# A change to a kernel

A Trainium2 kernel in raw Bass. Each change is traced through the code before it is run; then its result is given, and at the end why.

## The inputs

The reference program's inputs, by name, type and shape:

~~~text
x: float32 [32, 64, 256]
cond_64: float32 [32, 64]
mask_BxS_bf1: bool [32, 64]
L0_cond_g_norm: float32 [256]
L0_cond_Wq: float32 [256, 1024]
L0_cond_Wkv: float32 [256, 128]
L0_cond_q_scale: float32 [64]
L0_cond_k_scale: float32 [64]
L0_cond_null_attn_bias: float32 [16]
L0_cond_w0: float32 [1, 256]
L0_cond_b0: float32 [256]
L0_cond_g0: float32 [256]
L0_cond_w1: float32 [256, 256]
L0_cond_b1: float32 [256]
L0_cond_g1: float32 [256]
L0_cond_w2: float32 [256, 16]
L0_cond_b2: float32 [16]
L0_cond_Wout: float32 [1024, 256]
L0_cond_g_out: float32 [256]
L0_attn_Wq: float32 [256, 256]
L0_attn_Wk: float32 [256, 256]
L0_attn_Wv: float32 [256, 256]
L0_attn_Wo: float32 [256, 256]
L0_attn_decay_logit: float32 []
L0_attn_out_scale: float32 []
L0_cond2_wt: float32 [8, 256]
L0_cond2_wg: float32 [8, 64]
L0_cond2_w_gate: float32 [8, 256, 128]
L0_cond2_w_up: float32 [8, 256, 128]
L0_cond2_w_down: float32 [8, 128, 256]
L0_cond2_sw_gate: float32 [256, 256]
L0_cond2_sw_up: float32 [256, 256]
L0_cond2_sw_down: float32 [256, 256]
L0_ffn_W1: float32 [256, 1024]
L0_ffn_b1: float32 [1024]
L0_ffn_W2: float32 [1024, 256]
L0_ffn_b2: float32 [256]
~~~

## The kernel

This version passes the check below. Parts that the changes do not touch are left out, as marked.

~~~python
import concourse.bass as bass
from concourse import mybir
from contextlib import ExitStack
F32 = mybir.dt.float32
F32R = mybir.dt.float32r
U32 = mybir.dt.uint32
I32 = mybir.dt.int32
U8 = mybir.dt.uint8
ALU = mybir.AluOpType
ACT = mybir.ActivationFunctionType
AX_X = mybir.AxisListType.X
P = 128
B, S, D = (32, 64, 256)
T = B * S
NT = T // P
KD = D // P
H, DH = (16, 64)
HP = H // 2
NK = S + 1
# ... lines 20 to 27 left out
INTER = 1024
FB = INTER // P
G = 4
GT = T // G
TG = GT // P
SB = GT // S
BATCHES = ((0, 4), (4, 8), (12, 4))
# ... lines 35 to 39 left out
USED = SLOTS - 1
FULL = 16
FULL_PAIRS = FULL // 2
PHASES = ((0, FULL), (FULL, SLOTS))
ROWS = E * CAP + E * P
XQ = 4
ZPARTS = 4
# ... lines 47 to 52 stand in the diff
    with ctx:
        def sb(name, shape, dt=F32, scope=ctx):
            return scope.enter_context(nc.sbuf_tensor(name, shape, dt))
        xs = sb('xs', [P, NT, D])
# ... lines 57 to 61 left out
        b1c, wgT, condT = late[:, 0:FB], late[0:DH, FB:FB + E], late[0:DH, FB + E:FB + E + B]
# ... lines 63 to 70 left out
        rmask = [sb(f'rmask{b}', [P, E, n + 1]) for b, (t0, n) in enumerate(BATCHES)]
        ohs = [sb(f'ohs{b}', [P, E, n + 1], F32R) for b, (t0, n) in enumerate(BATCHES)]
        cs = [sb(f'cs{b}', [P, E, n + 1], F32R) for b, (t0, n) in enumerate(BATCHES)]
# ... lines 74 to 76 left out
        yrow = sb('yrow', [P, NT, 2], U32)
# ... lines 78 to 91 left out
        with ExitStack() as first:
# ... lines 93 to 103 left out
            bias = s1('bias', [P, H, NK])
# ... lines 105 to 179 left out
        yg = sb('yg', [P, 2, 2, TG, D])
# ... lines 181 to 190 left out
        w2_h = sb('w2_h', [P, FB, D], F32R)
# ... lines 192 to 217 left out
        w2_l = sb('w2_l', [P, FB, D], F32R)
        with ExitStack() as dense:
            fstage = sb('fstage', [P, 2, 2 * BANK], scope=dense)
        yT_h = sb('yT_h', [P, KD, GT], F32R)
        yT_l = sb('yT_l', [P, KD, GT], F32R)
# ... lines 223 to 226 left out
        hw = sb('hw', [P, 2, GT])
        hh = sb('hh', [P, 2, GT], F32R)
        hl = sb('hl', [P, 2, GT], F32R)
# ... lines 230 to 232 left out
        bank = [ctx.enter_context(nc.psum_tensor(f'bank{i}', [P, BANK], F32)) for i in range(8)]
        xdram = nc.dram_tensor('slot_x', (ROWS, D), F32, kind='Internal')
        ydram = nc.dram_tensor('slot_y', (USED * P, D), F32, kind='Internal')
        rel_dram = nc.dram_tensor('rel_scratch', (H, S, S), F32, kind='Internal')
        sems = {}
        for n in '''ld_x0 ld_x1 ld_x2 ld_rows ld_qkv ld_q2 ld_out0 ld_out1 ld_att ld_w1 ld_w2 ld_cols ld_nulls ld_mask ld_late st_rel ld_bias ld_u ld_f st_out
# ... lines 239 to 246 left out
                    f_h f_l b2_h b2_hl x1T_t x1T_h x1T_l f2_c lg_t lgs ra
                    ohs rank_t pos tab st_zero st_x st_xl ld_xq0 ld_xq1 ld_xq2 ld_xq3 st_y0 st_y1 ld_g0 ld_g1 ld_g2 ld_g3
                    bx_t bxh bxl bgu_t bg ba bh bht_t bhh bhl bdn_t by
                    gate_t up_t gs lk hw hh hl down_t p ym yv yT_t yT_h yT_l f1_t fr fh fl f2_t obuf'''.split():
# ... lines 251 to 255 left out
        def due(count):
            return max(count, 0) if isinstance(count, int) else count
# ... lines 258 to 267 left out
        X_GROUPS = ((0, 2), (2, 4), (4, 8), (8, 12), (12, NT))
# ... lines 269 to 287 left out
        def pipeline(e, body, after={}):
# ... lines 289 to 298 left out
        def logits_at(g):
            return bank[1][:, g * TG * 2 * E:(g + 1) * TG * 2 * E]
        def ranks_at(b):
            t0, n = BATCHES[b]
            return bank[1][:, BANK // 2 + t0 * E:BANK // 2 + (t0 + n) * E].rearrange('p (e t) -> p e t', t=n)
# ... lines 304 to 309 left out
            return bank[(2, 6, 4, 6, 4, 0, 6, 4)[n]]
        def up_bank(n):
            return bank[(3, 7, 5, 7, 5, 1, 7, 5)[n]]
        def rows_bank(g, k):
# ... lines 314 to 319 stand in the diff
            return bank[3 + s % 2]
        def hidden_turned(s):
            return bank[5][:, s % 2 * 2 * P:(s % 2 + 1) * 2 * P]
        def at_tile(t3, i):
            if isinstance(i, int):
                return t3[:, i, :]
            return t3[:, bass.ds(i, 1), :].rearrange('p o d -> p (o d)')
        def at_col(t2, i):
            return t2[:, i:i + 1] if isinstance(i, int) else t2[:, bass.ds(i, 1)]
        def split_passes(e, dst, stat, mov, start, stop, **kw):
            e.matmul(dst, stat[0], mov[0], start=start, stop=False, **kw)
            e.matmul(dst, stat[0], mov[1], start=False, stop=False, **kw)
            return e.matmul(dst, stat[1], mov[0], start=False, stop=stop, **kw)
# ... lines 333 to 335 left out
        NU = G * NS
# ... lines 337 to 339 left out
        def _(e):
# ... lines 341 to 353 left out
            for n in range(2):
                part = slice(n * HP // 2, (n + 1) * HP // 2)
# ... lines 356 to 359 left out
            ladder = bass.AP(tensor=ladder.tensor, offset=ladder.offset, ap=[ladder.ap[0], [-1, S], [1, S]])
# ... lines 361 to 363 left out
            e.dma_start(bias[0:S, :, 0:S], rel_dram.ap().rearrange('h i j -> i h j')).then_inc(sems['ld_bias'], 16)
            for r in range(2):
                e.dma_start(bias[S:P, :, 0:S].rearrange('p (c r) j -> p c r j', r=2)[:, :, 1 - r, :], by_pair[:, :, r, :]).then_inc(sems['ld_bias'], 16)
# ... lines 367 to 383 left out
            for u in range(NS):
                e.wait_ge(sems['unit'], due(u))
                load_unit(gate_s, up_s, down_s, bass.ds(u, 1))
            zero_v = xdram.ap().rearrange('(c q p) d -> c p q d', c=ZPARTS, p=P)
            with e.Fori(0, ZPARTS) as x:
                e.wait_ge(sems['unit'], due(x + NS))
                load_unit(gate_e, up_e, down_e, bass.ds(x, 1))
                e.dma_start(zero_v[bass.ds(x, 1), :, :, :].rearrange('c p q d -> p (c q) d'), zrow[:, :].rearrange('p (o d) -> p o d', o=1).to_broadcast([P, ROWS // P // ZPARTS, D])).then_inc(sems['st_zero'], 16)
            with e.Fori(ZPARTS, E) as x:
                e.wait_ge(sems['unit'], due(x + NS))
                load_unit(gate_e, up_e, down_e, bass.ds(x, 1))
# ... lines 395 to 397 left out
            def load_tile(s, t, row_j):
                e.dma_start(xq[:, s % XQ, t, :], xdram.ap()[bass.ds(row_j, P), :]).then_inc(sems[f'ld_xq{s % XQ}'], 16)
# ... lines 400 to 403 left out
            def store_slots(s):
                e.wait_ge(sems['by'], due(s + 1))
                e.dma_start(ydram.ap()[2 * s * P:(2 * s + len(tiles_of(s))) * P, :].rearrange('(t p) d -> p t d', p=P), yb[:, s % 2, 0:len(tiles_of(s)), :]).then_inc(sems[f'st_y{s % 2}'], 16)
# ... lines 407 to 430 left out
            for g in range(G):
                for c in range(2):
                    e.wait_ge(sems['obuf'], due(2 * g + c + 1))
                    e.dma_start(out_v[:, g * TG + 2 * c:g * TG + 2 * c + 2, :], p_all[:, g * TG + 2 * c:g * TG + 2 * c + 2, :]).then_inc(sems['st_out'], 16)
            e.wait_ge(sems['st_out'], 16 * (2 * G))
        @block.gpsimd
        def _(e):
# ... lines 438 to 502 left out
            def norm_rows(n):
                t0, t1 = X_GROUPS[n]
                e.wait_ge(sems['mvx'], 2 * (n + 1))
                e.tensor_tensor(nmx[:, t0:t1], mvx[:, t0:t1, 0], fixed[:, 1:2].to_broadcast([P, t1 - t0]), ALU.mult)
                e.tensor_tensor(vex[:, t0:t1], mvx[:, t0:t1, 1], fixed[:, 0:1].to_broadcast([P, t1 - t0]), ALU.add).then_inc(sems['ln1_ve'], 1)
                e.wait_ge(sems['ln1_ve'], n + 1)
                e.tensor_tensor(rsx[:, t0:t1], vex[:, t0:t1], half[:, 0:t1 - t0], ALU.pow).then_inc(sems['ln1_rs'], 1)
                e.wait_ge(sems['ln1_rs'], n + 1)
                e.tensor_tensor(nbx[:, t0:t1], nmx[:, t0:t1], rsx[:, t0:t1], ALU.mult).then_inc(sems['ln1_nb'], 1)
            def after_norm0():
# ... lines 513 to 520 left out
                part = slice(0, HP // 2)
                e.tensor_tensor(wout_l[:, part, :], raw_out[:, part, :], wout_h[:, part, :].bitcast(F32), ALU.subtract).then_inc(sems['p_tables'], 1)
                e.wait_ge(sems['p_tables'], upto('p_tables'))
            def after_first_projection():
# ... lines 525 to 528 left out
                e.tensor_copy(bias[:, :, S:NK], nullb.rearrange('p (h o) -> p h o', o=1)).then_inc(sems['pc'], 1)
# ... lines 530 to 551 left out
            def mask_bias(i):
                e.wait_ge(sems['sim'], due(NS4 * i))
                e.tensor_tensor(biasm[:, :, :], bias[:, :, :], (mneg[:, i:i + 1, :] if isinstance(i, int) else mneg[:, bass.ds(i, 1), :]).to_broadcast([P, H, NK]), ALU.add).then_inc(sems['biasm'], 1)
            def split_unit(u):
                e.wait_ge(sems['unit_h'], due(u + 1))
                e.tensor_tensor(at_tile(wu_l, u), stage[:, :], at_tile(wu_h, u).bitcast(F32), ALU.subtract).then_inc(sems['unit'], 1)
            position_norm(0)
            def body(i, par, live, part):
# ... lines 560 to 581 left out
                if live(0):
                    e.wait_ge(sems['mx'], due(i + 1))
                    e.tensor_tensor(sim[:, :, :], sim[:, :, :], mx[:, :].rearrange('p (h o) -> p h o', o=1).to_broadcast([P, H, NK]), ALU.subtract).then_inc(sems['simc'], 1)
# ... lines 585 to 598 left out
            for b, (t0, n) in enumerate(BATCHES):
                e.wait_ge(sems['pos'], due(b + 1))
                for t in range(t0, t0 + n):
                    for r in range(2):
                        e.indirect_dma_start(out=xdram.ap()[:, :], out_offset=bass.IndirectOffsetOnAxis(ap=posi[:, t, r:r + 1], axis=0), in_=xs[:, t, :], in_offset=None).then_inc(sems['st_xl' if b == NB - 1 else 'st_x'], 16)
            def split_dense(c):
                e.wait_ge(sems['f_h'], due(c + 1))
                pick = lambda w1, w2: w1[:, c, :] if c < KD else w2[:, (c - KD) * 4:(c - KD) * 4 + 4, :].rearrange('p k n -> p (k n)')
                e.tensor_tensor(pick(w1_l, w2_l), fstage[:, c % 2, :], pick(w1_h, w2_h).bitcast(F32), ALU.subtract).then_inc(sems['f_l'], 1)
# ... lines 608 to 625 stand in the diff
            e.dma_start(rows[:, :], a['rows']).then_inc(sems['ld_rows'], 16)
            e.dma_start(raw_w1[:, :, :], a['c_w1'].rearrange('(k p) n -> p k n', p=P)).then_inc(sems['ld_w1'], 16)
            e.dma_start(w2p[:, :, :], a['c_w2'].rearrange('(k p) n -> p k n', p=P)).then_inc(sems['ld_w2'], 16)
            e.wait_ge(sems['pc'], 1)
# ... lines 630 to 637 left out
            def qkv_upper(c):
                for k in range(KD):
                    last = e.activation(wqkv_h[:, k, c * QB:(c + 1) * QB], raw_qkv[:, k, c * QB:(c + 1) * QB], ACT.Copy, scale=col(GN + k))
# ... lines 641 to 653 left out
            def wout_upper(n):
                part = slice(n * HP // 2, (n + 1) * HP // 2)
                e.wait_ge(sems[f'ld_out{n}'], 16 * 1)
                e.activation(wout_h[:, part, :], raw_out[:, part, :], ACT.Copy).then_inc(sems['a_wouth'], 1)
            def wvo_upper():
                e.wait_ge(sems['v_fold'], 2 + KD)
                e.activation(wvo_h[:, :, :], wvo_f[:, :, :], ACT.Copy).then_inc(sems['a_tables'], 1)
                e.wait_ge(sems['a_tables'], upto('a_tables'))
            def decay_power():
# ... lines 663 to 666 left out
                e.activation(col(LNA), col(EXA), ACT.Ln, bias=ones[:, 0:1].bitcast(F32)).then_inc(sems['a_decay'], 1)
                e.wait_ge(sems['a_decay'], upto('a_decay'))
                e.activation(col(LND), col(LNA), ACT.Identity, bias=col(MXN), scale=-1.0).then_inc(sems['a_decay'], 1)
# ... lines 670 to 673 left out
            def unit_weights(u):
                e.wait_ge(sems['ld_u'], 48 * (u + 1))
                e.activation(at_tile(wu_h, u), stage[:, :], ACT.Copy).then_inc(sems['unit_h'], 1)
            def wt_upper():
                e.wait_ge(sems['ld_late'], 16 * 2)
                e.activation(wt_h[:, :, :], wt_raw[:, :, :], ACT.Copy).then_inc(sems['a_tables'], 1)
                e.wait_ge(sems['a_tables'], upto('a_tables'))
            def body(i, par, live, part):
                if live(1):
                    e.wait_ge(sems['ln1_nb'], x_groups_for(i + 1 if isinstance(i, int) else i))
                    e.wait_ge(sems['xnT'], due(i + 1))
                    e.activation(xn[:, :], at_tile(xs, i + 1), ACT.Identity, bias=at_col(nbx, i + 1), scale=at_col(rsx, i + 1)).then_inc(sems['xn'], 1)
                at_step(after_xn, i)
                if live(0):
                    e.wait_ge(sems['kT_t'], due(i + 1))
                    e.activation(kh[:, :, 0:S], bank[0][:, 0:P].rearrange('p (b s) -> p b s', b=2), ACT.Copy, scale=col(KQS)).then_inc(sems['kh'], 1)
                    for n, c in enumerate((1, 0)):
                        e.wait_ge(sems['qT_t'], due(2 * i + n + 1))
                        e.activation(qT[:, 4 * c:4 * c + 4, :], bank[4 + c][:, :].rearrange('p (b t) -> p b t', b=4), ACT.Copy).then_inc(sems['qT'], 1)
                if live(1):
                    e.wait_ge(sems['xnT'], due(i + 2))
                    e.wait_ge(sems['qkv'], due(NB3 * (i + 1)))
                    e.activation(xnT_h[:, :, :], bank[0][:, 0:D].rearrange('p (k t) -> p k t', k=KD), ACT.Copy).then_inc(sems['xnT_h'], 1)
                def probabilities_copy():
                    e.wait_ge(sems['av_t'], due(2 * (i - 1)))
                    for c in range(2):
                        e.wait_ge(sems['pT_t'], due(2 * (i - 1) + c + 1))
                        e.activation(pT[:, 4 * c:4 * c + 4, :], bank[4 + c][:, :].rearrange('p (b t) -> p b t', b=4), ACT.Copy).then_inc(sems['pT'], 1)
                if live(-1) and not live(0):
                    probabilities_copy()
                if live(-2):
                    e.wait_ge(sems['ln2_nb'], due(i - 1))
                    e.wait_ge(sems['rt_t'], due(i - 3))
                    e.activation(zn[:, par, :], bank[6][:, 0:D], ACT.Identity, bias=nb2[:, 0:1], scale=rs2[:, 0:1]).then_inc(sems['zn'], 1)
                if live(-3):
                    e.wait_ge(sems['rt_t'], due(i - 2))
                    e.wait_ge(sems['vo_t'], due(i - 3))
                    e.activation(rT_h[:, :, :], bank[7][:, 0:D].rearrange('p (k t) -> p k t', k=KD), ACT.Copy).then_inc(sems['rT_h'], 1)
# ... lines 712 to 714 left out
                def z_copy():
                    e.wait_ge(sems['znT_t'], due(i - 1))
                    e.wait_ge(sems['sc_t'], due(i - 2))
                    e.activation(znT[:, :, :], bank[0][:, 0:D].rearrange('p (k t) -> p k t', k=KD), ACT.Copy).then_inc(sems['znT'], 1)
# ... lines 719 to 730 left out
                if live(1):
                    e.wait_ge(sems['rn'], due(NB3 * (i + 1) + 1))
                    e.wait_ge(sems['kT_t'], due(i + 1))
                    e.activation(kn2[:, :, :], bank[NB3][:, QB - 2 * DH:QB - DH].rearrange('p (o d) -> p o d', o=1).to_broadcast([P, 2, DH]), ACT.Copy, scale=rn[:, H:H + 1]).then_inc(sems['kn2'], 1)
                if live(-1):
                    e.wait_ge(sems['wo_t'], due(i - 1))
                    for b in range(2):
                        e.wait_ge(sems['av_t'], due(2 * (i - 1) + b + 1))
                        e.activation(oT_h[:, :, b * S:(b + 1) * S], bank[6 + b][:, :].rearrange('p (c t) -> p c t', c=HP), ACT.Identity, bias=col(NVC)).then_inc(sems['oT_h'], 1)
# ... lines 740 to 744 left out
                if live(-2):
                    e.wait_ge(sems['uT_t'], due(i - 1))
                    e.activation(uT[:, :, :], bank[5][:, 0:D].rearrange('p (k t) -> p k t', k=KD), ACT.Copy).then_inc(sems['uT'], 1)
                if part is not None and part[1] == 0 and live(0):
                    unit_weights(part[0])
            def split_dense(c):
                e.wait_ge(sems['ld_f'], 16 * (2 if c < KD else 4))
                dst = w1_h[:, c, :] if c < KD else w2_h[:, (c - KD) * 4:(c - KD) * 4 + 4, :].rearrange('p k n -> p (k n)')
                e.activation(dst, fstage[:, c % 2, :], ACT.Copy).then_inc(sems['f_h'], 1)
            def x_upper(g):
                for k in range(KD):
                    e.wait_ge(sems['x1T_t'], due(KD * g + k + 1))
                    e.activation(x_parts(g, k)[0], rows_bank(g, k)[:, :], ACT.Copy).then_inc(sems['x1T_h'], 1)
            def router_exp(b):
                t0, n = BATCHES[b]
                e.wait_ge(sems['lgs'], due(b + 1))
                e.activation(le[:, t0:t0 + n, :], lg[:, t0:t0 + n, :], ACT.Exp, scale=0.5).then_inc(sems['ra'], 1)
            def first_x():
                e.wait_ge(sems['lg_t'], 1)
                e.wait_ge(sems['p_const'], 2)
                e.activation(cg[:, :, 0, :], bank[1][0:2, 0:NT * E].rearrange('p (t e) -> p t e', e=E), ACT.Copy).then_inc(sems['a_tables'], 1)
# ... lines 766 to 768 left out
            def unit_gate(n):
                e.wait_ge(sems['gate_t'], due(n + 1))
                e.wait_ge(sems['lk'], due(n))
                e.activation(gs[:, :], gate_bank(n)[:, :], ACT.Copy, scale=0.01).then_inc(sems['gs'], 1)
            def unit_upper(n):
                e.wait_ge(sems['hw'], due(n + 1))
                if n >= 2:
                    e.wait_ge(sems['down_t'], due(n - 1))
                e.activation(hh[:, n % 2, :], hw[:, n % 2, :], ACT.Copy).then_inc(sems['hh'], 1)
            def shared_out(g):
                e.wait_ge(sems['down_t'], due(NS * (g + 1)))
                for c in range(2):
                    e.activation(p_all[:, g * TG + 2 * c:g * TG + 2 * c + 2, :], bank[2 + c][:, :].rearrange('p (t n) -> p t n', t=2), ACT.Copy).then_inc(sems['p'], 1)
# ... lines 782 to 796 left out
            def slot_x(s):
                e.wait_ge(sems['bx_t'], due(s + 1))
                e.wait_ge(sems['bgu_t'], due(s - 1))
                e.activation(bxT_h[:, s % 2, 0:len(tiles_of(s)), :, :].rearrange('p t k m -> p (t k m)'), turned_bank(s)[:, 0:len(tiles_of(s)) * D], ACT.Copy).then_inc(sems['bxh'], 1)
            def slot_leak(s):
# ... lines 802 to 804 left out
                e.activation(bg[:, 0:n, :], hidden_bank(s)[:, :].rearrange('p (t h m) -> p t h m', t=2, h=2)[:, 0:n, 0, :], ACT.Copy, scale=0.01).then_inc(sems['bg'], 1)
            def slot_h(s):
# ... lines 807 to 809 left out
                e.activation(bhT_h[:, s % 2, 0:n, :], hidden_turned(s).rearrange('p (t m) -> p t m', t=2)[:, 0:n, :], ACT.Copy).then_inc(sems['bhh'], 1)
            def slot_y(s):
# ... lines 812 to 814 left out
                e.activation(yb[:, s % 2, 0:n, :], bank[6 + s % 2][:, :].rearrange('p (t n) -> p t n', t=2)[:, 0:n, :], ACT.Copy).then_inc(sems['by'], 1)
            e.activation(b2hl[:, :], b2r[:, :], ACT.Copy).then_inc(sems['b2_h'], 1)
# ... lines 817 to 833 left out
                if n == 6:
                    shared_out(2)
            shared_out(3)
            def y_upper(g):
# ... lines 838 to 857 stand in the diff
            e.wait_ge(sems['pc'], 5)
            hidden = [bank[5][0:DH, 0:D], bank[7][0:DH, 0:D]]
            def position_stats(n):
                e.wait_ge(sems['t_mlp'], n + 1)
# ... lines 862 to 867 left out
            def position_scale(n):
                e.wait_ge(sems['p_ln'], due(n + 1))
                e.tensor_scalar(h0[:, :], hidden[n], mv[0:DH, 1, 0:1], col(LNR, DH), ALU.subtract, ALU.mult).then_inc(sems['v_hn'], 1)
                e.wait_ge(sems['v_hn'], upto('v_hn'))
            position_stats(0)
            def lower_qkv(c):
                e.wait_ge(sems['a_qkvh'], due(NB3 - c))
                for k in range(KD):
                    cols = slice(c * QB, (c + 1) * QB)
                    last = e.scalar_tensor_tensor(wqkv_l[:, k, cols], raw_qkv[:, k, cols], col(GN + k), wqkv_h[:, k, cols].bitcast(F32), ALU.mult, ALU.subtract)
# ... lines 878 to 927 left out
            def wout_lower():
                e.wait_ge(sems['a_wouth'], 2)
                part = slice(HP // 2, HP)
                e.tensor_tensor(wout_l[:, part, :], raw_out[:, part, :], wout_h[:, part, :].bitcast(F32), ALU.subtract).then_inc(sems['v_lower'], 1)
# ... lines 932 to 941 left out
            def wvo_lower():
                e.wait_ge(sems['a_tables'], 1)
                e.tensor_tensor(wvo_l[:, :, :], wvo_f[:, :, :], wvo_h[:, :, :].bitcast(F32), ALU.subtract).then_inc(sems['v_lower'], 1)
                e.wait_ge(sems['v_lower'], upto('v_lower'))
            def wt_lower():
                e.wait_ge(sems['a_tables'], 2)
                e.tensor_tensor(wt_l[:, :, :], wt_raw[:, :, :], wt_h[:, :, :].bitcast(F32), ALU.subtract).then_inc(sems['v_lower'], 1)
# ... lines 949 to 953 left out
            def row_stats(n):
                t0, t1 = X_GROUPS[n]
                e.wait_ge(sems[('ld_x0', 'ld_x1', 'ld_x1', 'ld_x2', 'ld_x2')[n]], 16 * 1)
                for t in range(t0, t1):
                    last = e.bn_stats(stx[:, t - t0, :], xs[:, t, :])
# ... lines 959 to 961 left out
                for t in range(t0, t1):
                    last = e.bn_aggr(mvx[:, t, :], stx[:, t - t0, :])
# ... lines 964 to 969 left out
            def split_unit(u):
                e.wait_ge(sems['unit_h'], u + 1)
                e.tensor_tensor(at_tile(wu_l, u), stage[:, :], at_tile(wu_h, u).bitcast(F32), ALU.subtract).then_inc(sems['unit'], 1)
            def body(i, par, live, part):
# ... lines 974 to 986 left out
                if live(1):
                    e.wait_ge(sems['xnT_h'], due(i + 2))
                    e.tensor_tensor(xnT_l[:, :, :], bank[0][:, 0:D].rearrange('p (k t) -> p k t', k=KD), xnT_h[:, :, :].bitcast(F32), ALU.subtract).then_inc(sems['xnT_l'], 1)
# ... lines 990 to 1004 left out
                if live(-3):
                    e.wait_ge(sems['rT_h'], due(i - 2))
                    e.tensor_tensor(rT_l[:, :, :], bank[7][:, 0:D].rearrange('p (k t) -> p k t', k=KD), rT_h[:, :, :].bitcast(F32), ALU.subtract).then_inc(sems['rT_l'], 1)
# ... lines 1008 to 1021 left out
                if live(-1):
                    for b in range(2):
                        e.wait_ge(sems['oT_h'], due(2 * (i - 1) + b + 1))
                        e.scalar_tensor_tensor(oT_l[:, :, b * S:(b + 1) * S], bank[6 + b][:, :].rearrange('p (c t) -> p c t', c=HP), col(NVC), oT_h[:, :, b * S:(b + 1) * S].bitcast(F32), ALU.add, ALU.subtract).then_inc(sems['oT_l'], 1)
# ... lines 1026 to 1053 left out
            def x_lower(g):
                for k in range(KD):
                    e.wait_ge(sems['x1T_h'], due(KD * g + k + 1))
                    e.tensor_tensor(x_parts(g, k)[1], rows_bank(g, k)[:, :], x_parts(g, k)[0].bitcast(F32), ALU.subtract).then_inc(sems['x1T_l'], 1)
            def logits_of(b):
                t0, n = BATCHES[b]
                return bank[1][:, t0 * 2 * E:(t0 + n) * 2 * E].rearrange('p (t two e) -> p t e two', two=2, e=E)
# ... lines 1061 to 1065 left out
            def router_logits(b):
                t0, n = BATCHES[b]
                ts = slice(t0, t0 + n)
                e.wait_ge(sems['lg_t'], due(1 + (t0 + n) // TG))
                rlink(e.reduce_sum(lg[:, ts, :], logits_of(b), AX_X))
                rlink(e.reduce_max(lmax[:, ts], lg[:, ts, :], AX_X))
                e.tensor_tensor(lg[:, ts, :], lg[:, ts, :], over_experts(lmax[:, ts], n), ALU.subtract).then_inc(sems['lgs'], 1)
            def router_best(b):
                t0, n = BATCHES[b]
                ts = slice(t0, t0 + n)
# ... lines 1076 to 1080 left out
                for t in range(t0, t0 + n):
# ... lines 1082 to 1084 left out
                for t in range(t0, t0 + n):
                    last = e.max_index(topi[:, t, :], top[:, t, :], score[:, t, :])
                rlink(last)
            def router_marks(b):
                t0, n = BATCHES[b]
                ts = slice(t0, t0 + n)
# ... lines 1091 to 1099 left out
            def router_places(b):
                t0, n = BATCHES[b]
                ts = slice(t0, t0 + n)
# ... lines 1103 to 1116 left out
            def slot_table(phase):
# ... lines 1118 to 1123 left out
                if phase == 1:
                    rlink(e.tensor_tensor(avail[:, :], avail[:, :], own[:, 0, :], ALU.subtract))
# ... lines 1126 to 1129 left out
                words = slice(lo // WORD, hi // WORD)
                rlink(e.reduce_sum(slot_w[:, words], slot_d[:, 0:n].rearrange('p (w n) -> p w n', n=WORD), AX_X))
                e.tensor_copy(tab_w[0:1, words], slot_w[:, words]).then_inc(sems['tab'], 1)
            def slot_rows(phase):
                lo, hi = PHASES[phase]
                n = hi - lo
                rlink(e.tensor_tensor(own[:, phase, :], ends[:, phase, 1:E + 1], ends[:, phase, 0:E], ALU.subtract))
                rlink(e.tensor_scalar(skip[:, :], own[:, phase, :], -1.0, float(CAP // P), ALU.mult, ALU.add))
                if phase == 1:
                    rlink(e.tensor_tensor(skip[:, 0:E - 1], skip[:, 0:E - 1], own[:, 0, 1:E], ALU.add))
                    rlink(e.tensor_tensor(skip[:, 0:E - 1], skip[:, 0:E - 1], own[:, 0, 0:E - 1], ALU.subtract))
# ... lines 1141 to 1148 left out
            def row_shift():
                rlink(e.scalar_tensor_tensor(from_row[:, :], iota_e[:, :], float(CAP // P), own[:, 0, :], ALU.mult, ALU.add))
                rlink(e.scalar_tensor_tensor(shift[:, 0, :], iota_e[:, :], -float(CAP // P), ends[:, 0, 0:E], ALU.mult, ALU.add))
                rlink(e.scalar_tensor_tensor(shift[:, 1, :], ends[:, 1, 0:E], float(FULL), ends[:, 0, 1:E + 1], ALU.add, ALU.subtract))
# ... lines 1153 to 1156 left out
            def row_table():
                rlink(e.tensor_tensor(rprod[:, :, :, :], oh[:, :, :, :], rk[:, :, :].rearrange('p e (t o) -> p t o e', o=1).to_broadcast([P, NT, 2, E]), ALU.mult))
                rlink(e.reduce_sum(posf[:, :, :], rprod[:, :, :, :], AX_X))
                e.tensor_copy(yrow[:, :, :], posf[:, :, :]).then_inc(sems['tab'], 1)
            def unit_leak(n):
                e.wait_ge(sems['gs'], due(n + 1))
                e.wait_ge(sems['hw'], due(n))
                if n == 0:
                    e.wait_ge(sems['av_t'], 2 * NT)
                e.scalar_tensor_tensor(lk[:, :], gate_bank(n)[:, :], 1.0, gs[:, :], ALU.mult, ALU.max).then_inc(sems['lk'], 1)
            def unit_product(n):
                e.wait_ge(sems['lk'], due(n + 1))
                e.wait_ge(sems['up_t'], due(n + 1))
                if n >= 2:
                    e.wait_ge(sems['hl'], due(n - 1))
                    e.wait_ge(sems['hh'], due(n - 1))
                elif n == 0:
                    e.wait_ge(sems['wo_t'], NT)
                e.tensor_tensor(hw[:, n % 2, :], lk[:, :], up_bank(n)[:, :], ALU.mult).then_inc(sems['hw'], 1)
            def unit_lower(n):
                e.wait_ge(sems['hh'], due(n + 1))
                e.tensor_tensor(hl[:, n % 2, :], hw[:, n % 2, :], hh[:, n % 2, :].bitcast(F32), ALU.subtract).then_inc(sems['hl'], 1)
            pipeline(e, body, {-2: after_first_stats})
            router_places(1)
            unit_leak(0)
            unit_product(0)
            x_lower(3)
            unit_leak(1)
# ... lines 1185 to 1191 left out
            unit_leak(2)
# ... lines 1193 to 1196 left out
            unit_leak(3)
            unit_product(3)
            unit_lower(3)
            unit_leak(4)
            unit_product(4)
            unit_lower(4)
            def second_bias():
                e.wait_ge(sems['b2_h'], 1)
                rlink(e.tensor_tensor(b2r[:, :], b2r[:, :], b2hl[:, :].bitcast(F32), ALU.subtract))
                rlink(e.tensor_scalar(b2hl[:, :], b2hl[:, :].bitcast(F32), ident[0:2, 0:1], None, ALU.mult))
                e.scalar_tensor_tensor(b2hl[:, :], b2r[:, :], ident[0:2, 1:2], b2hl[:, :].bitcast(F32), ALU.mult, ALU.add).then_inc(sems['b2_hl'], 1)
            def slot_xl(s):
                e.wait_ge(sems['bxh'], due(s + 1))
                n = len(tiles_of(s))
                e.tensor_tensor(bxT_l[:, s % 2, 0:n, :, :].rearrange('p t k m -> p (t k m)'), turned_bank(s)[:, 0:n * D], bxT_h[:, s % 2, 0:n, :, :].rearrange('p t k m -> p (t k m)').bitcast(F32), ALU.subtract).then_inc(sems['bxl'], 1)
# ... lines 1212 to 1220 left out
            def slot_hl(s):
                e.wait_ge(sems['bhh'], due(s + 1))
                n = len(tiles_of(s))
                e.tensor_tensor(bhT_l[:, s % 2, 0:n, :], hidden_turned(s).rearrange('p (t m) -> p t m', t=2)[:, 0:n, :], bhT_h[:, s % 2, 0:n, :].bitcast(F32), ALU.subtract).then_inc(sems['bhl'], 1)
            slot_xl(0)
            for s in range(PAIRS2):
# ... lines 1227 to 1238 left out
                    row_table()
                elif s == 11:
                    router_weights()
                elif s == 12:
# ... lines 1243 to 1285 stand in the diff
            e.wait_ge(sems['pc'], 5)
            e.wait_ge(sems['ld_rows'], 16 * 1)
            e.matmul(bank[5][0:DH, 0:D], posrow[:, 0:DH], rows[:, 0:D], start=True, stop=True).then_inc(sems['t_mlp'], 1)
            def run_in(b, n):
# ... lines 1290 to 1345 left out
            def body(i, par, live, part):
# ... lines 1347 to 1391 left out
                def score(r, c):
                    dst, lo = score_place(r, c)
                    for b in range(2):
                        head = slice((r ^ b) * DH, ((r ^ b) + 1) * DH)
# ... lines 1396 to 1440 left out
                if live(1):
                    e.wait_ge(sems['xnT_l'], due(i + 2))
                    e.wait_ge(sems['sim'], due(NS4 * (i + 1)))
                    for m, c in enumerate(BANKS3):
# ... lines 1445 to 1447 left out
                        for k in range(KD):
                            last = split_passes(e, bank[1 + c][:, 0:QB], (xnT_h[:, k, :], xnT_l[:, k, :]), (wqkv_h[:, k, c * QB:(c + 1) * QB], wqkv_l[:, k, c * QB:(c + 1) * QB]), k == 0, k == KD - 1)
# ... lines 1450 to 1456 left out
                if live(-1):
                    if not live(1):
                        before_av()
                    for q in range(2):
                        rows = slice(q * S, (q + 1) * S)
# ... lines 1462 to 1468 left out
                if live(-3):
                    if not live(-1):
                        e.wait_ge(sems['rT_l'], due(i - 2))
                    for k in range(KD):
                        last = split_passes(e, bank[4][:, 0:D], (rT_h[:, k, :], rT_l[:, k, :]), (wvo_h[:, k, :], wvo_l[:, k, :]), k == 0, k == KD - 1)
# ... lines 1474 to 1480 left out
            def x_transpose(g):
                e.wait_ge(sems['x1T_l'], due(KD * g))
                for k in range(KD):
                    for t in range(TG):
                        last = e.transpose(rows_bank(g, k)[:, t * P:(t + 1) * P], xs[:, g * TG + t, k * P:(k + 1) * P], ident[:, :])
                    last.then_inc(sems['x1T_t'], 1)
            def logits(g):
# ... lines 1488 to 1491 left out
                elif g == G - 1:
                    e.wait_ge(sems['pos'], 2)
                e.matmul(logits_at(g), pair_of[:, :], cg[:, g * TG:(g + 1) * TG, :, :], start=True, stop=False, skip_group_check=True)
                for t in range(TG):
# ... lines 1496 to 1509 left out
            def into_hidden(n, offset, dst, name, parts=range(KD)):
                g, u = divmod(n, NS)
                for k in parts:
                    w = slice(offset + k * M, offset + (k + 1) * M)
                    last = split_passes(e, dst[:, :], (wu_h[:, u, w], wu_l[:, u, w]), x_parts(g, k), k == 0, k == KD - 1)
                if KD - 1 in parts:
                    last.then_inc(sems[name], 1)
            def gate(n):
                if n == 0:
                    e.wait_ge(sems['unit'], NS)
                    e.wait_ge(sems['x1T_l'], KD * (G - 1))
                elif n == 2:
                    e.wait_ge(sems['x1T_l'], KD * G)
# ... lines 1523 to 1527 left out
            def up(n, parts=range(KD)):
                if n in (3, 4):
                    e.wait_ge(sems['hw'], n - 1)
# ... lines 1531 to 1533 left out
            def down(n):
                g, u = divmod(n, NS)
                e.wait_ge(sems['hl'], due(n + 1))
                e.wait_ge(sems['p'], due(2 * g))
                e.wait_ge(sems['hw'], 1)
                for t in range(TG):
                    dst = bank[2 + t // 2][:, t % 2 * D:(t % 2 + 1) * D]
                    token = slice(t * P, (t + 1) * P)
                    upper_passes(e, dst, (wu_h[:, u, 2 * D:3 * D], wu_l[:, u, 2 * D:3 * D]), hh[:, n % 2, token], u == 0 and t % 2 == 0, skip_group_check=True)
                    last = e.matmul(dst, hl[:, n % 2, token], wu_h[:, u, 2 * D:3 * D], start=False, stop=u == NS - 1, skip_group_check=True)
# ... lines 1544 to 1584 left out
            def slot_weights(w, u, k):
                return w[:, bass.ds(u, 1), 0:2 * D].rearrange('p o (h k m) -> p (o h) k m', h=2, k=KD)[:, :, k, :]
            def slot_down(w, u):
                return w[:, bass.ds(u, 1), 2 * D:3 * D].rearrange('p o n -> p (o n)')
# ... lines 1589 to 1595 left out
            def slot_gate_up(s):
                e.wait_ge(sems['bxl'], due(s + 1))
                e.wait_ge(sems['bh'], due(s - 1))
                for t in tiles_of(s):
                    u = slot_unit(2 * s + t)
                    dst = hidden_bank(s)[:, t * D:(t + 1) * D]
                    for k in range(KD):
                        last = split_passes(e, dst, (bxT_h[:, s % 2, t, k, :], bxT_l[:, s % 2, t, k, :]), (slot_weights(wu_h, u, k), slot_weights(wu_l, u, k)), k == 0, k == KD - 1)
# ... lines 1604 to 1610 left out
            def slot_down_project(s):
                e.wait_ge(sems['bhl'], due(s + 1))
                e.wait_ge(sems['by'], due(s - 1))
                for t in tiles_of(s):
                    u = slot_unit(2 * s + t)
                    last = split_passes(e, bank[6 + s % 2][:, t * D:(t + 1) * D], (bhT_h[:, s % 2, t, :], bhT_l[:, s % 2, t, :]), (slot_down(wu_h, u), slot_down(wu_l, u)), True, True)
# ... lines 1617 to 1619 left out
            e.wait_ge(sems['hw'], EARLY)
# ... lines 1621 to 1636 left out
            slot_down_project(PAIRS2 - 1)
            down(4)
            gate(6)
            up(6)
# ... lines 1641 to 1698 stand in the diff
_SHORT = {'x': 'x', 'cond': 'cond_64', 'mask': 'mask_BxS_bf1', 'c_g_norm': 'L0_cond_g_norm', 'c_Wq': 'L0_cond_Wq', 'c_Wkv': 'L0_cond_Wkv', 'c_q_scale': 'L0_cond_q_scale', 'c_k_scale': 'L0_cond_k_scale', 'c_nullb': 'L0_cond_null_attn_bias', 'c_w0': 'L0_cond_w0', 'c_b0': 'L0_cond_b0', 'c_g0': 'L0_cond_g0', 'c_w1': 'L0_cond_w1', 'c_b1': 'L0_cond_b1', 'c_g1': 'L0_cond_g1', 'c_w2': 'L0_cond_w2', 'c_b2': 'L0_cond_b2', 'c_Wout': 'L0_cond_Wout', 'c_g_out': 'L0_cond_g_out', 't_Wq': 'L0_attn_Wq', 't_Wk': 'L0_attn_Wk', 't_Wv': 'L0_attn_Wv', 't_Wo': 'L0_attn_Wo', 't_decay': 'L0_attn_decay_logit', 't_oscale': 'L0_attn_out_scale', 'm_wt': 'L0_cond2_wt', 'm_wg': 'L0_cond2_wg', 'm_wgate': 'L0_cond2_w_gate', 'm_wup': 'L0_cond2_w_up', 'm_wdown': 'L0_cond2_w_down', 'm_sg': 'L0_cond2_sw_gate', 'm_su': 'L0_cond2_sw_up', 'm_sd': 'L0_cond2_sw_down', 'f_W1': 'L0_ffn_W1', 'f_b1': 'L0_ffn_b1', 'f_W2': 'L0_ffn_W2', 'f_b2': 'L0_ffn_b2'}
_PACKED = ('mask', 'c_b2', 'c_g_norm', 'c_k_scale', 'c_q_scale', 't_decay', 't_oscale', 'c_nullb', 'c_w0', 'c_b0', 'c_g0', 'c_b1', 'c_g1', 'm_wt', 'm_wg', 'f_b1')
def _pack(v):
    import numpy as np
# ... lines 1703 to 1708 left out
    late = [v['f_b1'].reshape(FB, P).T, half(v['m_wg'].T), half(v['cond'].T), v['m_wt'].reshape(E, KD, P).transpose(2, 1, 0).reshape(P, KD * E)]
    rows = np.stack([np.concatenate([v['c_w0'].reshape(D), v['c_b1']]), np.concatenate([v['c_b0'], np.zeros_like(v['c_b1'])])])
    maskp = np.repeat(v['mask'].reshape(NT, 2, S).transpose(1, 0, 2).reshape(2, NT * S), S, axis=0).view(np.uint8)
    return {'cols': np.concatenate(cols, axis=1), 'late': np.concatenate(late, axis=1), 'rows': rows, 'maskp': maskp, 'nulls': np.stack([np.concatenate([v['cond'][0], b, v['cond'][1]]) for b in (v['c_nullb'], v['c_nullb'].reshape(HP, 2)[:, ::-1].reshape(H))])}
# ... lines 1713 to 1732 left out
~~~

## The check

Each version is built for the chip and then run in the instruction-level simulator with its race detector on. The run must end, and the outputs must be finite and agree with the reference within bounds. A version can fail by a data race, a semaphore race, a deadlock, NaN or inf, wrong values, a read of memory that it has not written, or a refusal by the build. The simulator fills memory that was never written with NaN and refuses most reads of bytes that still belong to an earlier tile.

## Change 1, to the kernel above

~~~diff
--- before.py
+++ after.py
@@ -47,6 +47,8 @@
 BIG = 1.5e+38
 EPS = 1e-05
 BANK = 512
+ROUNDS = ((0, 2), (2, 4), (6, 4), (10, 4), (14, 2))
+NR = len(ROUNDS)
 LATE = FB + E + B + KD * E
 def adaln_attention_ffn(nc, a, out):
     ctx = ExitStack()
@@ -314,6 +316,12 @@
             return bank[2 + k] if g < G - 1 else bank[4 + k]
         def tiles_of(s):
             return range(min(2, USED - 2 * s))
+        def gathers_before(g, t):
+            return sum(t < n for t0, n in ROUNDS[:g])
+        def chunks_before(g):
+            return sum(n // 2 for t0, n in ROUNDS[:g])
+        def columns(g):
+            return slice(0, ROUNDS[g][1] * P)
         def turned_bank(s):
             return bank[s % 2 * 2]
         def hidden_bank(s):
@@ -608,18 +616,18 @@
             for c in range(4):
                 split_dense(c)
             def gather(g, t):
-                if g >= 1:
-                    e.wait_ge(sems[f'ld_g{t}'], 32 * g)
+                if gathers_before(g, t):
+                    e.wait_ge(sems[f'ld_g{t}'], 32 * gathers_before(g, t))
+                if g >= 2:
                     e.wait_ge(sems['fh'], due(FB * (g - 1) + t + 1))
-                if g >= 2:
                     e.wait_ge(sems['yT_t'], due(KD * (g - 1)))
                 for r in range(2):
-                    e.indirect_dma_start(out=yg[:, g % 2, r, t, :], out_offset=None, in_=ydram.ap()[:, :], in_offset=bass.IndirectOffsetOnAxis(ap=yrow[:, g * TG + t, r:r + 1], axis=0)).then_inc(sems[f'ld_g{t}'], 16)
+                    e.indirect_dma_start(out=yg[:, g % 2, r, t, :], out_offset=None, in_=ydram.ap()[:, :], in_offset=bass.IndirectOffsetOnAxis(ap=yrow[:, ROUNDS[g][0] + t, r:r + 1], axis=0)).then_inc(sems[f'ld_g{t}'], 16)
             e.wait_ge(sems['tab'], 5)
             for c in range(2):
                 e.wait_ge(sems[f'st_y{c}'], 16 * (PAIRS2 // 2))
-            for g in range(G):
-                for t in range(TG):
+            for g in range(NR):
+                for t in range(ROUNDS[g][1]):
                     gather(g, t)
         @block.scalar
         def _(e):
@@ -838,20 +846,20 @@
                 for k in range(KD):
                     e.wait_ge(sems['yT_t'], due(KD * g + k + 1))
                     e.wait_ge(sems['f1_t'], due(FB * g))
-                    e.activation(yT_h[:, k, :], bank[k][:, :], ACT.Copy).then_inc(sems['yT_h'], 1)
+                    e.activation(yT_h[:, k, columns(g)], bank[k][:, columns(g)], ACT.Copy).then_inc(sems['yT_h'], 1)
             y_upper(0)
-            for g in range(G):
+            for g in range(NR):
                 for j in range(FB):
                     e.wait_ge(sems['f1_t'], due(FB * g + j + 1))
                     e.wait_ge(sems['down_t'], due(NU))
                     if j >= 2:
                         e.wait_ge(sems['f2_t'], due((FB - 1) * g + j - 1))
                     else:
-                        e.wait_ge(sems['f2_c'], due(2 * g))
-                    e.activation(hh[:, j % 2, :], bank[4 + j % 2][:, :], ACT.Relu, bias=b1c[:, j:j + 1]).then_inc(sems['fh'], 1)
+                        e.wait_ge(sems['f2_c'], due(chunks_before(g)))
+                    e.activation(hh[:, j % 2, columns(g)], bank[4 + j % 2][:, columns(g)], ACT.Relu, bias=b1c[:, j:j + 1]).then_inc(sems['fh'], 1)
                     e.wait_ge(sems['fl'], due(FB * g + j - 1))
-                    e.activation(hw[:, j % 2, :], bank[4 + j % 2][:, :], ACT.Relu, bias=b1c[:, j:j + 1]).then_inc(sems['fr'], 1)
-                if g + 1 < G:
+                    e.activation(hw[:, j % 2, columns(g)], bank[4 + j % 2][:, columns(g)], ACT.Relu, bias=b1c[:, j:j + 1]).then_inc(sems['fr'], 1)
+                if g + 1 < NR:
                     y_upper(g + 1)
         @block.vector
         def _(e):
@@ -1243,43 +1251,43 @@
                     second_bias()
             slot_hl(PAIRS2 - 1)
             def mix_first(g, t):
-                i = g * TG + t
-                e.wait_ge(sems[f'ld_g{t}'], 32 * (g + 1))
-                e.wait_ge(sems['p'], due(2 * (g + 1)))
+                i = ROUNDS[g][0] + t
+                e.wait_ge(sems[f'ld_g{t}'], 32 * (gathers_before(g, t) + 1))
+                e.wait_ge(sems['p'], due(2 * (i // TG + 1)))
                 e.scalar_tensor_tensor(yg[:, g % 2, 0, t, :], yg[:, g % 2, 0, t, :], topw[:, i, 0:1], p_all[:, i, :], ALU.mult, ALU.add).then_inc(sems['ym'], 1)
             def mix_second(g, t):
-                i = g * TG + t
+                i = ROUNDS[g][0] + t
                 e.wait_ge(sems['ym'], due(i + 1))
                 e.scalar_tensor_tensor(yg[:, g % 2, 0, t, :], yg[:, g % 2, 1, t, :], topw[:, i, 1:2], yg[:, g % 2, 0, t, :], ALU.mult, ALU.add).then_inc(sems['yv'], 1)
             for n in range(EARLY, NU):
+                unit_leak(n)
                 if n == NU - 1:
-                    for t in range(2):
-                        mix_first(0, t)
-                        mix_second(0, t)
-                unit_leak(n)
+                    mix_first(0, 0)
+                    mix_second(0, 0)
                 unit_product(n)
                 unit_lower(n)
+            mix_first(0, 1)
+            mix_second(0, 1)
             def y_lower(g):
                 for k in range(KD):
                     e.wait_ge(sems['yT_h'], due(KD * g + k + 1))
-                    e.tensor_tensor(yT_l[:, k, :], bank[k][:, :], yT_h[:, k, :].bitcast(F32), ALU.subtract).then_inc(sems['yT_l'], 1)
-            for t in range(2, TG):
-                mix_first(0, t)
-                mix_second(0, t)
+                    e.tensor_tensor(yT_l[:, k, columns(g)], bank[k][:, columns(g)], yT_h[:, k, columns(g)].bitcast(F32), ALU.subtract).then_inc(sems['yT_l'], 1)
             y_lower(0)
-            for g in range(G):
+            for g in range(NR):
+                t0, n = ROUNDS[g]
+                coming = ROUNDS[g + 1][1] if g + 1 < NR else 0
                 for j in range(FB):
                     e.wait_ge(sems['fr'], due(FB * g + j + 1))
-                    e.tensor_tensor(hl[:, j % 2, :], hw[:, j % 2, :], hh[:, j % 2, :].bitcast(F32), ALU.subtract).then_inc(sems['fl'], 1)
-                    if g + 1 < G and 2 <= j < 2 + TG:
+                    e.tensor_tensor(hl[:, j % 2, columns(g)], hw[:, j % 2, columns(g)], hh[:, j % 2, columns(g)].bitcast(F32), ALU.subtract).then_inc(sems['fl'], 1)
+                    if 2 <= j < 2 + coming:
                         mix_first(g + 1, j - 2)
-                    if g + 1 < G and 3 <= j < 3 + TG:
+                    if 3 <= j < 3 + coming:
                         mix_second(g + 1, j - 3)
-                if g + 1 < G:
+                if g + 1 < NR:
                     y_lower(g + 1)
-                for c in range(2):
-                    i = g * TG + 2 * c
-                    e.wait_ge(sems['f2_c'], due(2 * g + c + 1))
+                for c in range(n // 2):
+                    i = t0 + 2 * c
+                    e.wait_ge(sems['f2_c'], due(chunks_before(g) + c + 1))
                     e.tensor_tensor(p_all[:, i:i + 2, :], bank[6 + c][:, :].rearrange('p (t n) -> p t n', t=2), xs[:, i:i + 2, :], ALU.add).then_inc(sems['obuf'], 1)
         @block.tensor
         def _(e):
@@ -1641,58 +1649,59 @@
             down(5)
             gate(7)
             up(7)
-            def y_transpose(g, tiles=range(TG)):
+            def y_transpose(g):
+                t0, n = ROUNDS[g]
                 e.wait_ge(sems['yT_l'], due(KD * g))
-                for t in tiles:
-                    e.wait_ge(sems['yv'], due(TG * g + t + 1))
+                for t in range(n):
+                    e.wait_ge(sems['yv'], due(t0 + t + 1))
                     for k in range(KD):
                         ins = e.transpose(bank[k][:, t * P:(t + 1) * P], yg[:, g % 2, 0, t, k * P:(k + 1) * P], ident[:, :])
-                        if t == TG - 1:
+                        if t == n - 1:
                             ins.then_inc(sems['yT_t'], 1)
             down(6)
             e.wait_ge(sems['hw'], NU - 1)
-            y_transpose(0, range(2))
             down(7)
-            y_parts = [(yT_h[:, k, :], yT_l[:, k, :]) for k in range(KD)]
+            y_transpose(0)
             e.wait_ge(sems['f_l'], 4)
             e.wait_ge(sems['b2_hl'], 1)
             e.wait_ge(sems['by'], due(PAIRS2))
-            y_transpose(0, range(2, TG))
             def first(g, j):
                 e.wait_ge(sems['fr'], due(FB * g + j - 1))
                 w1 = [(w1_h[:, k, j * P:(j + 1) * P], w1_l[:, k, j * P:(j + 1) * P]) for k in range(KD)]
+                y_parts = [(yT_h[:, k, columns(g)], yT_l[:, k, columns(g)]) for k in range(KD)]
                 if j > 0:
                     for k in range(KD):
-                        last = split_passes(e, bank[4 + j % 2][:, :], w1[k], y_parts[k], k == 0, k == KD - 1)
+                        last = split_passes(e, bank[4 + j % 2][:, columns(g)], w1[k], y_parts[k], k == 0, k == KD - 1)
                 else:
                     for k in range(KD):
                         e.wait_ge(sems['yT_h'], due(KD * g + k + 1))
                         for n in range(2):
-                            e.matmul(bank[4][:, :], w1[k][n], yT_h[:, k, :], start=k == 0 and n == 0, stop=False)
+                            e.matmul(bank[4][:, columns(g)], w1[k][n], y_parts[k][0], start=k == 0 and n == 0, stop=False)
                     for k in range(KD):
                         e.wait_ge(sems['yT_l'], due(KD * g + k + 1))
-                        last = e.matmul(bank[4][:, :], w1[k][0], yT_l[:, k, :], start=False, stop=k == KD - 1)
+                        last = e.matmul(bank[4][:, columns(g)], w1[k][0], y_parts[k][1], start=False, stop=k == KD - 1)
                 last.then_inc(sems['f1_t'], 1)
             def second(g, j):
                 e.wait_ge(sems['fh'], due(FB * g + j + 1))
-                place = [bank[6 + t // 2][:, t % 2 * D:(t % 2 + 1) * D] for t in range(TG)]
+                place = [bank[6 + t // 2][:, t % 2 * D:(t % 2 + 1) * D] for t in range(ROUNDS[g][1])]
                 if j == 0:
-                    e.wait_ge(sems['obuf'], due(2 * g))
-                    for c in range(2):
+                    e.wait_ge(sems['obuf'], due(chunks_before(g)))
+                    for c in range(ROUNDS[g][1] // 2):
                         e.matmul(bank[6 + c][:, :], ones[0:2, :], b2hl[:, :].rearrange('p (o n) -> p o n', o=1).to_broadcast([2, 2, D]), start=True, stop=False, skip_group_check=True)
-                for t in range(TG):
+                for t in range(ROUNDS[g][1]):
                     upper_passes(e, place[t], (w2_h[:, j, :], w2_l[:, j, :]), hh[:, j % 2, t * P:(t + 1) * P], False, skip_group_check=True)
                 e.wait_ge(sems['fl'], due(FB * g + j + 1))
-                for t in range(TG):
+                for t in range(ROUNDS[g][1]):
                     last = e.matmul(place[t], hl[:, j % 2, t * P:(t + 1) * P], w2_h[:, j, :], start=False, stop=j == FB - 1, skip_group_check=True)
-                    if j == FB - 1 and t == 1:
+                    if j == FB - 1 and t % 2 == 1:
                         last.then_inc(sems['f2_c'], 1)
-                last.then_inc(sems['f2_c' if j == FB - 1 else 'f2_t'], 1)
-            for g in range(G):
+                if j < FB - 1:
+                    last.then_inc(sems['f2_t'], 1)
+            for g in range(NR):
                 for j in range(FB + 2):
                     if j < FB:
                         first(g, j)
-                    if j == FB and g + 1 < G:
+                    if j == FB and g + 1 < NR:
                         y_transpose(g + 1)
                     if j >= 2:
                         second(g, j - 2)
~~~

### Trace

1. Hunks in order.
- Constants: `ROUNDS` of (2,4,4,4,2) tiles, `NR` = 5.
- Helpers `gathers_before`, `chunks_before`, `columns`.
- Pool `gather`: new counts on `ld_g{t}`. The `fh` wait now starts at g>=2, and the `yrow` index follows the round.
- Scalar: `y_upper` and the relu loop slice by `columns(g)`, with `f2_c` counted by chunks.
- Vector: `mix_first`/`mix_second` are reindexed. Tile 0 is mixed after `unit_leak(7)` and tile 1 after the loop. `y_lower` and the output loop go by rounds.
- Tensor: `y_transpose(0)` becomes whole, after `down(7)` and ahead of the `f_l`, `b2_hl` and `by` waits. `first`/`second` are narrowed.

2. `ld_g{t}` counts. Prior gathers are 0,1,2,3,4 for t=0,1. For t=2,3 they are 0,1,2 in rounds 1 to 3. `gather(1,2)` has none before it and skips the wait; `mix_first(1,2)` waits for 32. Round 4, t=0 waits for 128 and its mix for 160. Each new pair of DMAs on a semaphore is issued only after the earlier pairs have landed, so no wait can be met by later increments.

3. Reuse of `yg`. Round g writes half g%2, last used by round g-2. `gather(2)` waits for `yT_t` >= 2, which means `y_transpose(0)` is done; the r=1 data was read before that through `yv`. Round 1 uses half 1, which has no earlier tail user, so the dropped `fh` wait leaves no hazard there. Round 4 waits for `yT_t` >= 6, the end of round 2. These close.

4. Can the gathers deadlock? `gather(2,3)` waits for `fh` >= 12, round 1 with j=3. Vector needs that gather at j=5 of round 1. Scalar reaches j=3 after `f2_t` >= 7+2 = 9, which is `second(1,1)`, independent of the gather. There is no cycle. `gather(4,1)` needs 26, in round 3, and its mix comes at j=3 of that round.

5. Mix order. `ym` and `yv` rise by one per tile in tile order 0 to 15. With `coming`=4, firsts run at j=2..5 and seconds at j=3..6. With 2, they run at j=2,3 and j=3,4. `p` is waited at 2*(i//4+1): tile 4 needs 4 and tile 15 needs 8. `mix_first(0,0)` inside n=7 needs only `p` >= 2 and gather (0,0), neither of which depends on `down(7)`, so `hl` reaches 8.

6. Output chunks. `f2_c` rises at odd t on the last j: 1,2,2,2,1, total 8. `chunks_before` is 0,1,3,5,7. Chunk k covers tiles 2k and 2k+1, matching the sync loop's `due(2 * g + c + 1)` against `g * TG + 2 * c`. In round 4 only bank 6 is seeded, by `for c in range(ROUNDS[g][1] // 2)`, and only places 0,1 are used. `second` with j=0 waits for `obuf` at the same count, so bank 6 has been read out.

7. Narrowed operands. `first` starts at k==0, clears the `has_written` bits of the whole bank, then writes 256 or 512 columns; readers use the same `columns(g)`. `hh`, `hl` and `hw` slots are guarded by `f2_t` 7g+j-1, `f2_c` for j<2, and `fl`. `bank[k]` is refilled only after `yT_l` >= 2g, and `yT_h` only after `f1_t` >= 8g. Nothing unwritten is read.

8. Banks 0 and 1 at `y_transpose(0)`: the last earlier users are gate and up of unit 5, covered by `e.wait_ge(sems['hw'], NU - 1)`, kept ahead of it. Bank 4 in `first(0,0)` follows unit 7, covered by `down(7)` waiting for `hl` 8.

9. The moved waits. What did `e.wait_ge(sems['f_l'], 4)` cover besides `w1_l`? `fstage = sb('fstage', [P, 2, 2 * BANK], scope=dense)` is 8 KiB per partition and its scope closes just before `yT_h` and `yT_l`, 4 KiB each. Released space is taken up again, so they lie on `fstage` slots 0 and 1. Readers of `fstage` include Pool's `e.tensor_tensor(pick(w1_l, w2_l), fstage[:, c % 2, :], ...).then_inc(sems['f_l'], 1)`; c=2 reads slot 0 and c=3 slot 1.

10. Before the change, `yT_t` first rose in `y_transpose(0, range(2, TG))`, behind the `f_l` wait. So `y_upper(0)`, waiting for `yT_t`, followed all Pool reads. Now `t == n - 1` with n=2 raises `yT_t` before that wait. `y_upper(0)` waits only for `yT_t` and `f1_t` 0; `y_lower(0)` only for `yT_h`. Neither waits for `f_l`.

11. Is another chain present? `yT_t` follows `yv`, then `ym`, then `ld_g0`/`ld_g1`, then gathers issued by Pool after `split_dense(3)`. Between them Pool waits for `tab` and `st_y`, not `f_l`. So the order rests on Pool issue order alone. The Trainium skill's GPSIMD page says that completion gates only what waits on the instruction's semaphore and does not hold back the next Pool instruction; one core may still be working while another goes on. Descriptor generation uses only a pair of cores. The DMA's semaphore therefore does not establish that the other cores have finished reading `fstage`.

12. Do the `fstage` loads help? At most they would follow the c=0 and c=1 splits before refilling the slots (those lines are left out); no load follows c=2 and c=3. Scalar's own `fstage` reads raise `f_h`, for which Pool waits before the gathers that lead to `yT_t`, and Scalar waits for `yT_t` before its `yT_h` writes, so they are safe. Pool's reads by c=2 and c=3 stay unordered with the writes of `yT_h` (Scalar) and `yT_l` (Vector).

13. Weighing. Counts, chunks, banks and slots all close. The one open place is `yT_h`/`yT_l` written over `fstage` without `f_l`. In time the Pool reads are probably long over, so values should hold; a detector that credits Pool issue order would accept it. On the documented ordering, a data race report is the likelier first failure, with a pass close behind.

Verdict before the run: it fails with a data race (chance of passing: 45 in 100).

### Result

The version failed with a data race.

~~~text
RaceCondition: Single-core race (core 0)
WRITE(yT_h) without proper synchronization with prior op READ(fstage) which is Pool instruction #273, but this WRITE is only synchronized with Pool instructions through #272.
Prior Instruction I-1271 :  PL TensorTensor wait:S[s_f_h]>=3 out=[dt.float32r@w2_l_set:[[2048, 128], [1, 1024]]] in=[dt.float32@fstage_set:[[2048, 128], [1, 1024]], dt.float32@w2_h_set:[[2048, 128], [1, 1024]]] op=AluOpType.subtract  update:S[s_f_l]++1
Current Instruction I-2256 : ACT Activation wait:S[s_f1_t]>=0 out=[dt.float32r@yT_h_set:[[1024, 128], [1, 256]]] in=[dt.float32@bank0_set:[[512, 128], [1, 256]], 0, 1, 0] func=ActivationFunctionType.Copy  update:S[s_yT_h]++1
~~~

## Trying a fix

Steps 9 to 12 found this fault. The prior READ(fstage), Pool #273, waits for `s_f_h` >= 3, so it is `split_dense(2)`; the WRITE(yT_h) is `y_upper(0)`, synchronized only through #272. Putting `f_l` back before `y_transpose(0)` orders Scalar and, through `yT_h`, Vector's `yT_l` too.

~~~diff
--- before.py
+++ after.py
@@ -1662,6 +1662,6 @@
             e.wait_ge(sems['hw'], NU - 1)
             down(7)
+            e.wait_ge(sems['f_l'], 4)
             y_transpose(0)
-            e.wait_ge(sems['f_l'], 4)
             e.wait_ge(sems['b2_hl'], 1)
             e.wait_ge(sems['by'], due(PAIRS2))
~~~

Every `yT_t` increment now follows `f_l` 4, so `yT_h` and then `yT_l` are written after all four Pool reads of `fstage`. No deadlock is added: Pool issues the four splits before the gathers on which `yv` already depends. The whole transpose stays after `down(7)` and before the other two waits. The remaining risk is a second fault hidden behind the early stop, in the round counts or in the earlier gathers into `yg` half 1; the recounts close. Chance of passing: 87 in 100.

The patched version passed the check.

The run confirms that `f_l` 4 ahead of `y_transpose(0)` closes the fault; the patched version was not run on a chip. It cures the fault and keeps the rounds, the whole transpose after `down(7)`, and its place ahead of the `b2_hl` and `by` waits. It gives up any overlap of that transpose with the dense splits. A wait for `f_l` in Scalar before `y_upper(0)` is another place, not run.

## Why change 1 failed

A write into bytes reused from a closed scope must be ordered after every old read; for a reader on another engine that takes a wait, or a chain of waits, on a signal which shows that the read has ended. By the skill's GPSIMD page, the mere issue of a later Pool instruction, here a gather, shows no such end of an earlier one. In the original kernel tiles 2 and 3, the last of which raises `yT_t`, came after the `f_l` wait, and that protected `yT_h` and `yT_l`. Harm on a chip is not run and not settled; the later waits and gathers probably leave the read time to end.

The trace in hindsight. The forecast of a data race was right and by the real cause. Steps 9 to 11 decided it and hold. Step 12 rested partly on the left-out loads; the message's #272 fits its bound that they order no more than the first two splits. The result settles step 13's doubt: the detector does not credit Pool issue order here. The like pair of `split_dense(3)` with `yT_l` was not reported; the patched version orders it too, through `f_l` >= 4. Recounted, `gather(2,3)` needs `fh` 12 as step 4 has it, and `f2_c` ends at 8 as in step 6.

To carry over. When a semaphore increment is moved ahead of a wait on the same engine, list every buffer that the wait guarded, including ones reusing a closed scope's bytes, and do not count a later Pool DMA's completion as completion of earlier Pool compute that Pool had not waited for, directly or by a chain of waits, or drained.
